# A change to a kernel

A Trainium2 kernel in raw Bass. Each change is traced through the code before it is run; then its result is given, and at the end why.

## The kernel

This version passes the check below. Parts that the changes do not touch are left out, as marked.

~~~python
import concourse.bass as bass
from concourse import mybir
from contextlib import ExitStack
F32 = mybir.dt.float32
F32R = mybir.dt.float32r
ACT = mybir.ActivationFunctionType
ALU = mybir.AluOpType
AX = mybir.AxisListType.X
P = 128
BATCH, LATENTS, DIM = 32, 64, 256
KEYS = 1601
TOK = BATCH * LATENTS
TT = TOK // P
# ... lines 14 to 23 left out
BANK = 512
# ... lines 25 to 40 left out
LN_GROUPS = TOK // BANK
GT = TT // LN_GROUPS
def nothing(engine, g):
    pass
def normalize_and_transpose(nc, tag, x_tok, xn, xn_T, ident, sp_start=None, pool_start=None,
                            pe_before=nothing, act_before=nothing, dve_before=nothing, pe_after=nothing):
# ... lines 47 to 59 left out
        block = ctx.enter_context(nc.Block())
        if sp_start is not None:
            @block.sync
            def _(sp):
                sp_start(sp)
        if pool_start is not None:
            @block.gpsimd
            def _(pool):
                pool_start(pool)
# ... lines 69 to 135 left out
        block = ctx.enter_context(nc.Block())
        @block.sync
        def _(sp):
            sp.dma_start(s.x_tok[:, :, :], d.x.rearrange("(t p) d -> p t d", p=P)).then_inc(loaded, 16)
            sp.wait_ge(loaded, 16)
        @block.gpsimd
        def _(pool):
            nc.gpsimd.memset(s.ident[:, :], 0.0).then_inc(filled, 1)
            pool.wait_ge(filled, 1)
            nc.gpsimd.affine_select(out=s.ident[:, :], in_=s.ident[:, :], compare_op=ALU.not_equal, fill=1.0,
                                    base=0, pattern=[[-1, P]], channel_multiplier=1).then_inc(filled, 1)
def project_queries(nc, d, s, xn_T):
    with ExitStack() as ctx:
# ... lines 149 to 153 left out
        banks = [ctx.enter_context(nc.psum_tensor(f"q_bank{i}", [P, BANK], F32)) for i in range(4)]
        loaded = ctx.enter_context(nc.semaphore("q_loaded"))
        mask_made = ctx.enter_context(nc.semaphore("mask_made"))
        hi_made = ctx.enter_context(nc.semaphore("weights_hi_made"))
        projected = ctx.enter_context(nc.semaphore("q_projected"))
        copied = ctx.enter_context(nc.semaphore("q_copied"))
        block = ctx.enter_context(nc.Block())
        @block.sync
        def _(sp):
            for dst, src in ((wq, d.W_Q), (wk, d.W_K), (wv, d.W_V)):
                sp.dma_start(dst[:, :, :], src.rearrange("(k p) n -> p k n", p=P)).then_inc(loaded, 16)
            sp.dma_start(bq[:, :], column_tiles(d.b_Q), allow_slow_non_contiguous=True).then_inc(loaded, 16)
            sp.dma_start(s.bk[:, :], column_tiles(d.b_K), allow_slow_non_contiguous=True).then_inc(loaded, 16)
        @block.gpsimd
        def _(pool):
            nc.gpsimd.memset(s.one[:, :], 1.0)
            nc.gpsimd.memset(tile_mask[:, :], 1.0).then_inc(mask_made, 1)
            pool.wait_ge(mask_made, 1)
            nc.gpsimd.affine_select(out=tile_mask[:, :], in_=tile_mask[:, :], compare_op=ALU.is_ge,
                                    fill=0.0, base=0, pattern=[[-HD, HPM]], channel_multiplier=1) \
                .then_inc(mask_made, 1)
            pool.wait_ge(mask_made, 2)
            nc.gpsimd.affine_select(out=tile_mask[:, :], in_=tile_mask[:, :], compare_op=ALU.is_ge,
                                    fill=0.0, base=HD - 1, pattern=[[HD, HPM]], channel_multiplier=-1) \
                .then_inc(mask_made, 1)
            pool.wait_ge(mask_made, 3)
            nc.gpsimd.tensor_tensor(s.head_mask[:, :], tile_mask[:, 0:HPG], tile_mask[:, HPG:HPM], ALU.add) \
                .then_inc(mask_made, 1)
# ... lines 182 to 202 left out
        def _(pe):
            pe.wait_ge(loaded, 80)
            n = 0
            for m in range(KD):
                for c in range(TOK // BANK):
                    if n >= 4:
                        pe.wait_ge(copied, 2 * (n - 3))
                    for k in range(KD):
                        last = nc.tensor.matmul(banks[n % 4][:, :], wq[:, k, m * P:(m + 1) * P],
                                                xn_T[:, k, c * BANK:(c + 1) * BANK],
                                                start=(k == 0), stop=(k == KD - 1))
                    last.then_inc(projected, 1)
                    n += 1
        @block.scalar
        def _(act):
            n = 0
            for m in range(KD):
                for c in range(TOK // BANK):
                    act.wait_ge(projected, n + 1)
                    for g in (2 * m, 2 * m + 1):
                        natural, other = lo_side(g), hi_side(g)
                        nc.scalar.activation(s.queries[natural, g, c * BANK:(c + 1) * BANK], banks[n % 4][natural, :],
                                             ACT.Identity, bias=bq[natural, m:m + 1]).then_inc(copied, 1)
                    n += 1
# ... lines 227 to 252 left out
        def sb(name, shape, dt=F32):
            return ctx.enter_context(nc.sbuf_tensor(name, shape, dt))
        def sem(name):
            return ctx.enter_context(nc.semaphore(name))
# ... lines 257 to 291 left out
        block = ctx.enter_context(nc.Block())
        NC = len(CHUNKS)
        n_v = sum(u is not None and u[0] == "v" for u in UNITS)
        pairs = (batches - 1) // 2
# ... lines 296 to 303 left out
        def _(sp):
            def load(b):
                for c, (start, size) in enumerate(CHUNKS):
                    g = b * NC + c
                    if not isinstance(b, int) or g >= 2:
                        sp.wait_ge(lo_split, g - 1)
                    sp.dma_start(s.ctx_whole[c % 2][:, :, 0:size],
                                 d.ctx_T[bass.ds(b, 1), :, start:start + size]
                                 .rearrange("a (k p) s -> p (a k) s", p=P)).then_inc(ctx_loaded[c % 2], 16)
            load(0)
            with sp.Fori(1, batches) as b:
                load(b)
# ... lines 316 to 335 left out
            def split(b, c):
                n = even(CHUNKS[c][1])
                pool.wait_ge(hi_split, b * NC + c + 1)
                nc.gpsimd.tensor_tensor(ctx_lo[c % 2][:, :, 0:n], s.ctx_whole[c % 2][:, :, 0:n],
                                        ctx_hi[c % 2][:, :, 0:n].bitcast(F32), ALU.subtract).then_inc(lo_split, 1)
# ... lines 341 to 376 left out
            def split(b, c):
                g = b * NC + c
                n = even(CHUNKS[c][1])
                dve.wait_ge(ctx_loaded[c % 2], (b * (NC // 2) + c // 2 + 1) * 16)
                if not isinstance(b, int) or g >= 2:
                    before = LAST_OF_CHUNK[c - 2] + (NU if c >= 2 else 0)
                    dve.wait_ge(unit_done, (b - 1) * NU + before + 1)
                nc.vector.tensor_copy(ctx_hi[c % 2][:, :, 0:n], s.ctx_whole[c % 2][:, :, 0:n]) \
                    .then_inc(hi_split, 1)
# ... lines 386 to 613 left out
    def sb(name, shape, dt=F32):
        return ctx.enter_context(nc.sbuf_tensor(name, shape, dt))
# ... lines 616 to 623 left out
def attention_output(nc, d, s, xn, xn_T):
    with ExitStack() as ctx:
        def sb(name, shape, dt=F32):
            return ctx.enter_context(nc.sbuf_tensor(name, shape, dt))
        def sem(name):
            return ctx.enter_context(nc.semaphore(name))
        G = HEADS // 4
        SPREAD_RING, OUTS_RING = 2, 3
# ... lines 632 to 641 left out
        spread = [ctx.enter_context(nc.psum_tensor(f"o_spread{i}", [P, PAIR, G * LATENTS], F32)) for i in range(SPREAD_RING)]
        outs = [ctx.enter_context(nc.psum_tensor(f"o_outs{i}", [P, BANK], F32)) for i in range(OUTS_RING)]
        loaded, cleared, sums_loaded = sem("o_loaded"), sem("o_cleared"), sem("o_sums_loaded")
# ... lines 645 to 648 left out
        projected, added, bias_added = sem("o_projected"), sem("o_added"), sem("o_bias_added")
# ... lines 650 to 663 left out
        def act_start(act):
            act.dma_start(bo[:, :], d.b_O.rearrange("(a n) -> a n", a=1).to_broadcast([P, DIM])).then_inc(loaded, 16)
            act.wait_ge(cleared, 2)
            for j in range(4):
                rows = slice(32 * j, 32 * j + HD)
# ... lines 669 to 679 left out
        def pool_start(pool):
# ... lines 681 to 685 left out
            nc.gpsimd.affine_select(out=row_of[:, :, :], in_=row_of[:, :, :], compare_op=ALU.not_equal, fill=1.0,
                                    base=0, pattern=[[-1, P], [0, 32]], channel_multiplier=1) \
# ... lines 688 to 692 left out
        def spread_inverses(pe, c):
            for t in range(CT * c, CT * (c + 1)):
                if t >= SPREAD_RING:
                    pe.wait_ge(divided, t + 1 - SPREAD_RING)
                for i in range(PAIR):
                    b = PAIR * t + i
                    last = nc.tensor.matmul(spread[t % SPREAD_RING][:, i, :],
# ... lines 700 to 702 left out
        def project(pe, c):
            pe.wait_ge(biased, G * (c + 1))
            for t in range(CT * c, CT * (c + 1)):
                if t >= OUTS_RING:
                    pe.wait_ge(added, t + 1 - OUTS_RING)
                for g in range(G):
                    last = nc.tensor.matmul(outs[t % OUTS_RING][:, 0:DIM], mixed_T[:, g, t * P:(t + 1) * P], wo[:, g, :],
# ... lines 710 to 745 left out
BC_COLS = 96
NCH = TOK // BANK
def ssm_weights(nc, ctx, s):
    def sb(name, shape):
        return ctx.enter_context(nc.sbuf_tensor(name, shape, F32))
# ... lines 751 to 773 left out
def ssm_projections(nc, d, s, xn_T):
    with ExitStack() as ctx:
        def sb(name, shape, dt=F32):
            return ctx.enter_context(nc.sbuf_tensor(name, shape, dt))
        def sem(name):
            return ctx.enter_context(nc.semaphore(name))
        BANKS, RING, ZRING = 8, 6, 4
# ... lines 781 to 786 left out
        banks = [ctx.enter_context(nc.psum_tensor(f"s_bank{i}", [P, BANK], F32)) for i in range(BANKS)]
        cleared, filled = sem("s_cleared"), sem("s_filled")
# ... lines 789 to 794 left out
        block = ctx.enter_context(nc.Block())
# ... lines 796 to 799 left out
        def _(sp):
            sp.wait_ge(xp_done, NCH)
            for i in range(2):
                sp.dma_start(d.bc[i, :, :], xp[32 * (i + 1):32 * (i + 1) + STATE, :]).then_inc(bc_stored, 16)
            for n in range(PIECES):
                m, cols = piece(n)
                sp.wait_ge(z_done, n + 1)
                sp.dma_start(d.z[m, :, cols], z[n % ZRING][:, :]).then_inc(z_stored[n % ZRING], 16)
            for i in range(ZRING):
                sp.wait_ge(z_stored[i], 16 * PIECES // ZRING)
            sp.wait_ge(bc_stored, 32)
        @block.gpsimd
        def _(pool):
            def lose(n):
                m, cols = piece(n)
                pool.wait_ge(rounded, n + 1)
                nc.gpsimd.tensor_tensor(lost[n % RING][:, :], s.delta[:, m, cols], lost[n % RING][:, :],
                                        ALU.subtract).then_inc(lost_ready, 1)
            for n in range(RING):
                lose(n)
            for n in range(PIECES):
                m, cols = piece(n)
                pool.wait_ge(dt_done, n + 1)
                nc.gpsimd.tensor_tensor(s.dtx[:, m, cols], s.delta[:, m, cols], s.xs[:, m, cols], ALU.mult)
                if n + RING < PIECES:
                    lose(n + RING)
        @block.tensor
        def _(pe):
# ... lines 828 to 838 left out
            def from_tokens(n, m, cols):
                out = bank(n)
                for k in range(KD):
                    last = nc.tensor.matmul(out[:, :], s.win[:, k, m * P:(m + 1) * P], xn_T[:, k, cols],
# ... lines 843 to 846 left out
            for c in range(NCH):
# ... lines 848 to 850 left out
                for k in range(KI):
                    last = nc.tensor.matmul(out[0:BC_COLS, :], s.wx[:, k, :], s.xs[:, k, cols],
# ... lines 853 to 927 left out
def ssm_scan(nc, d, s):
    with ExitStack() as ctx:
        def sb(name, shape, dt=F32):
            return ctx.enter_context(nc.sbuf_tensor(name, shape, dt))
        def sem(name):
            return ctx.enter_context(nc.semaphore(name))
# ... lines 934 to 945 left out
        y_added, y_done = sem("y_added"), sem("y_done")
        a_signed, wout_loaded = sem("a_signed"), sem("wout_loaded")
        block = ctx.enter_context(nc.Block())
# ... lines 949 to 979 left out
        def _(act):
            act.wait_ge(a_signed, 1)
            act.wait_ge(da_cut, KI)
            for half in range(HALVES):
                def decay(n, par, r):
                    for k in range(KI):
                        at_least(act, h_done, r + k + 1 - KI)
                        nc.scalar.activation(by_batch(da[k])[:, :, 1:],
                                             by_batch(s.delta[:, k, half * HALF:(half + 1) * HALF])[:, :, 1:],
                                             ACT.Exp, scale=s.a[:, k, bass.ds(n, 1)]).then_inc(da_done, 1)
                each_state(act, half, decay)
        @block.gpsimd
        def _(pool):
            for i in range(KI):
                nc.gpsimd.memset(by_batch(da[i])[:, :, 0:1], 0.0).then_inc(da_cut, 1)
            for half in range(HALVES):
                def terms(n, par, r):
                    pool.wait_ge(b_loaded[par], loads(half, n, par))
                    for k in range(KI):
                        at_least(pool, h_done, r + k + 1 - KI)
                        nc.gpsimd.tensor_tensor(dbx[k], s.dtx[:, k, half * HALF:(half + 1) * HALF],
                                                b_all[par][:, :], ALU.mult).then_inc(dbx_done, 1)
                each_state(pool, half, terms)
        @block.vector
        def _(dve):
            def scan(r, k):
# ... lines 1006 to 1008 left out
                nc.vector.tensor_tensor_scan(h[k][:, :], da[k], dbx[k], 0.0,
                                             ALU.mult, ALU.add).then_inc(h_done, 1)
# ... lines 1011 to 1017 left out
            nc.vector.tensor_scalar(s.a[:, :, :], s.a[:, :, :], -1.0, None, ALU.mult).then_inc(a_signed, 1)
            dve.wait_ge(da_cut, KI)
            for half in range(HALVES):
# ... lines 1021 to 1029 left out
                for k in range(KI):
# ... lines 1031 to 1034 left out
                    nc.vector.scalar_tensor_tensor(yk, s.xs[:, k, cols], s.dp[:, k:k + 1], y[k][:, :],
                                                   ALU.mult, ALU.add).then_inc(y_added, 1)
                    dve.wait_ge(y_added, out + 1)
                    dve.wait_ge(z_loaded[out % 2], 16 * (out // 2 + 1))
                    nc.vector.tensor_tensor(yk, yk, z[out % 2][:, :], ALU.mult).then_inc(y_done, 1)
        @block.tensor
        def _(pe):
            for half in range(HALVES):
                def add_up(n, par, r):
                    for k in range(KI):
# ... lines 1045 to 1047 left out
                        for c in range(HALF // BANK):
                            cols = slice(c * BANK, (c + 1) * BANK)
                            last = nc.tensor.matmul(y[k][:, cols], s.ident[:, :], hc[k % 2][:, cols],
                                                    start=(isinstance(n, int) and n == 0),
                                                    stop=(isinstance(n, int) and n == STATE - 1))
                        last.then_inc(summed, 1)
# ... lines 1054 to 1058 left out
def at_least(engine, semaphore, value):
    if not isinstance(value, int) or value > 0:
        engine.wait_ge(semaphore, value)
def ssm_output(nc, d, s, xn, xn_T, logits_bank):
    with ExitStack() as ctx:
        RING = 3
        banks = [ctx.enter_context(nc.psum_tensor(f"out_bank{i}", [P, BANK], F32)) for i in range(RING)]
        rw = ctx.enter_context(nc.sbuf_tensor("rw", [P, KD, EXPERTS], F32))
        rw_loaded = ctx.enter_context(nc.semaphore("rw_loaded"))
        projected = ctx.enter_context(nc.semaphore("out_projected"))
        added = ctx.enter_context(nc.semaphore("out_added"))
        bias_added = ctx.enter_context(nc.semaphore("out_bias_added"))
# ... lines 1071 to 1076 left out
        def pe_before(pe, g):
            for t in range(g * GT, (g + 1) * GT):
                if t >= RING:
                    pe.wait_ge(added, t + 1 - RING)
                for k in range(KI):
                    last = nc.tensor.matmul(banks[t % RING][:, 0:DIM], s.y[:, k, t * P:(t + 1) * P], s.wout[:, k, :],
                                            start=(k == 0), stop=(k == KI - 1))
                last.then_inc(projected, 1)
# ... lines 1085 to 1090 left out
        def dve_before(dve, g):
            for t in range(g * GT, (g + 1) * GT):
                dve.wait_ge(bias_added, t + 1)
                dve.wait_ge(projected, t + 1)
                nc.vector.tensor_tensor(s.x_tok[:, t, :], s.x_tok[:, t, :], banks[t % RING][:, 0:DIM], ALU.add) \
                    .then_inc(added, 1)
            dve.wait_ge(added, (g + 1) * GT)
        normalize_and_transpose(nc, "ln3", s.x_tok, xn, xn_T, s.ident, sp_start=sp_start, pool_start=pool_start,
                                pe_before=pe_before, dve_before=dve_before, pe_after=pe_after)
# ... lines 1100 to 1108 stand in the diff
        def sem(name):
            return ctx.enter_context(nc.semaphore(name))
        E = EXPERTS
        zeros = sb("zeros", [P, DIM])
# ... lines 1113 to 1121 left out
        before = sb("before", [P, TT, E, E])
        same = sb("same", [P, TT, E, E])
# ... lines 1124 to 1131 left out
        passed = sb("passed", [P, BLOCKS, E])
        block_f = sb("block_f", [P, BLOCKS])
# ... lines 1134 to 1146 stand in the diff
        chosen_ready = sem("chosen_ready")
        counted = sem("r_counted")
        block = ctx.enter_context(nc.Block())
# ... lines 1150 to 1159 stand in the diff
            nc.gpsimd.memset(earlier[:, :], 1.0).then_inc(made, 1)
            nc.gpsimd.memset(lower[:, :, :], 1.0).then_inc(made, 1)
            nc.gpsimd.memset(ones[:, :], 1.0).then_inc(made, 1)
            pool.wait_ge(made, 3)
            nc.gpsimd.affine_select(out=earlier[:, :], in_=earlier[:, :], compare_op=ALU.is_gt, fill=0.0,
                                    base=0, pattern=[[1, P]], channel_multiplier=-1).then_inc(made, 1)
            nc.gpsimd.affine_select(out=lower[:, :, :], in_=lower[:, :, :], compare_op=ALU.is_gt, fill=0.0,
                                    base=0, pattern=[[1, E], [-1, E]], channel_multiplier=0).then_inc(made, 1)
            nc.gpsimd.iota(fill_levels[:, :], pattern=[[SLOTS, MAX_NB]], base=0, channel_multiplier=0,
# ... lines 1169 to 1182 stand in the diff
            nc.scalar.activation(coef[:, :, :], coef[:, :, :], ACT.Exp).then_inc(exped, 1)
        @block.vector
        def _(dve):
            done = [0]
            def then(instruction):
                done[0] += 1
                instruction.then_inc(step, 1)
                dve.wait_ge(step, done[0])
            def over(a, shape):
                axes = "p t e" if len(a.shape) == 3 else "p t"
                return a.rearrange(f"{axes[:-1]}({axes[-1]} a) -> {axes} a", a=1).to_broadcast(shape)
            def across(a, shape):
                if len(a.shape) == 3:
                    return a.rearrange("p t (a e) -> p t a e", a=1).to_broadcast(shape)
# ... lines 1197 to 1203 stand in the diff
            nc.vector.tensor_tensor(coef[:, :, :], L, over(top[:, :], te), ALU.subtract).then_inc(shifted, 1)
            nc.vector.tensor_tensor(before[:, :, :, :], across(L, tee), over(L, tee), ALU.is_gt)
            then(nc.vector.tensor_tensor(same[:, :, :, :], across(L, tee), over(L, tee), ALU.is_equal))
            then(nc.vector.tensor_tensor(same[:, :, :, :], same[:, :, :, :],
                                         lower[:, :, :].rearrange("p (a i) j -> p a i j", a=1).to_broadcast(tee), ALU.mult))
# ... lines 1209 to 1233 left out
            then(nc.vector.tensor_scalar(start[:, :], start[:, :], float(SLOTS), None, ALU.mult))
            then(nc.vector.tensor_tensor(place[:, :, :], counts[:, 0:TT, :], across(start[:, :], te), ALU.add))
            then(nc.vector.tensor_tensor(place[:, :, :], place[:, :, :],
                                         prefix_bank[:, :].rearrange("p (t e) -> p t e", e=E), ALU.add))
            FAR = float(BLOCKS * SLOTS)
# ... lines 1239 to 1250 stand in the diff
        def sem(name):
            return ctx.enter_context(nc.semaphore(name))
# ... lines 1253 to 1263 left out
        rows = [sb(f"rows{i}", [P, ST, DIM]) for i in range(2)]
# ... lines 1265 to 1267 left out
        h_hi = sb("h_hi", [P, KF, SLOTS], F32R)
        h_lo = sb("h_lo", [P, KF, SLOTS], F32R)
        y = [sb(f"y_out{i}", [P, ST, DIM]) for i in range(2)]
        up = [ctx.enter_context(nc.psum_tensor(f"up{i}", [P, BANK], F32)) for i in range(QUARTERS)]
# ... lines 1272 to 1278 stand in the diff
        w1_hi_done, w1_split, w2_hi_done, w2_split = (
            sem("w1_hi_done"), sem("w1_split"), sem("w2_hi_done"), sem("w2_split"))
        b1_chosen = sem("b1_chosen")
        rows_turned, x_hi_done, x_split = sem("rows_turned"), sem("x_hi_done"), sem("x_split")
        up_done, gelu_done, h_hi_done, h_split = sem("up_done"), sem("gelu_done"), sem("h_hi_done"), sem("h_split")
# ... lines 1284 to 1290 stand in the diff
                body(i * 2 + 2, 0, True)
                body(i * 2 + 3, 1, True)
            for j in range(2 * pairs + 2, BLOCKS):
                body(j, j % 2, j + 1 < BLOCKS)
        @block.sync
        def _(sp):
            def load(j, par, more):
                e = sp.value_load(s.block_expert[0:1, bass.ds(j, 1)], min_val=0, max_val=EXPERTS - 1)
                at_least(sp, w1_split, j - 1)
                at_least(sp, w2_split, j - 1)
                sp.dma_start(w1[par][:, :, :], d.w1_T[bass.ds(e, 1), :, :].rearrange("a (k p) f -> p (a k) f", p=P)) \
# ... lines 1302 to 1332 stand in the diff
                if part == 0:
                    dve.wait_ge(w_loaded[par], (j - par) * 16 + 32)
                    at_least(dve, down_done, (j - 1) * ST)
# ... lines 1336 to 1341 left out
                elif part == 2:
                    dve.wait_ge(w2_hi_done, j + 1)
                    nc.vector.tensor_tensor(w2_lo[par][:, :, :], w2[par][:, :, :], w2_hi[par][:, :, :].bitcast(F32),
                                            ALU.subtract).then_inc(w2_split, 1)
                else:
# ... lines 1347 to 1353 stand in the diff
                    nc.vector.tensor_copy(h_hi[:, part, :], hidden[:, part, :]).then_inc(h_hi_done, 1)
                    dve.wait_ge(h_hi_done, j * QUARTERS + q + 1)
                    nc.vector.tensor_tensor(h_lo[:, part, :], hidden[:, part, :], h_hi[:, part, :].bitcast(F32),
                                            ALU.subtract).then_inc(h_split, 1)
# ... lines 1358 to 1368 stand in the diff
            each_block(dve, compute)
        @block.scalar
        def _(act):
# ... lines 1372 to 1381 stand in the diff
                    q, i = divmod(f, FQ)
                    if i == 0:
                        act.wait_ge(up_done, j * QUARTERS + q + 1)
                    nc.scalar.activation(hidden[:, f, :], up[q][:, i * SLOTS:(i + 1) * SLOTS], ACT.Gelu,
# ... lines 1386 to 1402 stand in the diff
                        last = nc.tensor.transpose(turned[:, (k * ST + t) * P:(k * ST + t + 1) * P],
                                                   rows[par][:, t, k * P:(k + 1) * P], s.ident[:, :])
                last.then_inc(rows_turned, 1)
            def compute(j, par, more):
                pe.wait_ge(w1_split, j + 1)
                pe.wait_ge(x_split, j + 1)
                for f in range(KF):
# ... lines 1410 to 1415 left out
                    for n, (w, x, k) in enumerate(parts):
                        last = nc.tensor.matmul(up[q][:, i * SLOTS:(i + 1) * SLOTS], w[par][:, k, cols], x[par][:, k, :],
                                                start=(n == 0), stop=(n == len(parts) - 1))
                    if i == FQ - 1:
                        last.then_inc(up_done, 1)
# ... lines 1421 to 1424 left out
                for f in range(KF):
# ... lines 1426 to 1428 left out
                    for t in range(ST):
                        for n, (h, w) in enumerate(((h_hi, w2_hi), (h_hi, w2_lo), (h_lo, w2_hi))):
                            last = nc.tensor.matmul(down[t][:, 0:DIM], h[:, f, t * P:(t + 1) * P], w[par][:, f, :],
                                                    start=(f == 0 and n == 0), stop=(f == KF - 1 and n == 2))
                        if f == KF - 1:
                            last.then_inc(down_done, 1)
            turn(0, 0)
# ... lines 1436 to 1470 stand in the diff
            return ctx.enter_context(nc.sbuf_tensor(name, shape, dt))
        x_tok, ident = sb("x_tok", [P, TT, DIM]), sb("ident", [P, P])
        with ExitStack() as inner:
# ... lines 1474 to 1476 left out
            with ExitStack() as first:
                xn_T = first.enter_context(nc.sbuf_tensor("xn_T1", [P, KD, TOK], F32))
                xn = first.enter_context(nc.sbuf_tensor("xn1", [P, TT, DIM], F32))
                normalize_and_transpose(nc, "ln1", x_tok, xn, xn_T, ident)
                project_queries(nc, d, s, xn_T)
            attention(nc, d, s)
# ... lines 1483 to 1489 stand in the diff
                inner.enter_context(nc.sbuf_tensor("dp", [P, KI], F32))
            ssm_weights(nc, inner, s)
            xn_T = inner.enter_context(nc.sbuf_tensor("xn_T", [P, KD, TOK], F32))
            attention_output(nc, d, s, xn, xn_T)
            s.xs = inner.enter_context(nc.sbuf_tensor("xs", [P, KI, TOK], F32))
            with ExitStack() as scanned:
# ... lines 1496 to 1500 left out
                s.dbx = [xn[:, 4 * k:4 * k + 4, :].rearrange("p t n -> p (t n)") for k in range(KI)]
                s.wout = s.win[:, 0, :].rearrange("p (k n) -> p k n", k=KI)
                s.bout = s.win[:, 1, 0:DIM]
# ... lines 1504 to 1511 stand in the diff
    names = dict(W_Q="xattn_W_Q", b_Q="xattn_b_Q", W_K="xattn_W_K", b_K="xattn_b_K", W_V="xattn_W_V",
# ... lines 1513 to 1523 left out
def build(nc, shapes):
    def array(name):
        return nc.dram_tensor(f"in_{name}", shapes[name], F32, kind="ExternalInput").ap()
# ... lines 1527 to 1534 left out
    d.w1_T, d.b1_T, d.w2_T, d.b2 = array("w1_T"), array("b1_T"), array("w2_T"), array("b2")
# ... lines 1536 to 1543 stand in the diff
    import concourse.bacc as bacc
    from concourse.bass_utils import run_bass_kernel_spmd
# ... lines 1546 to 1550 left out
~~~

## The check

Each version is built for the chip and then run in the instruction-level simulator with its race detector on. The run must end, and the outputs must be finite and agree with the reference within bounds. A version can fail by a data race, a semaphore race, a deadlock, NaN or inf, wrong values, a read of memory that it has not written, or a refusal by the build. The simulator fills memory that was never written with NaN and refuses most reads of bytes that still belong to an earlier tile.

## Change 1, to the kernel above

~~~diff
--- before.py
+++ after.py
@@ -1100,9 +1100,10 @@
 SLOTS = 256
 BLOCKS = (2 * TOK + EXPERTS * (SLOTS - 1)) // SLOTS
 ST = SLOTS // P
+SLOT_TILES = BLOCKS * ST
 MAX_NB = TOK // SLOTS
 U32 = mybir.dt.uint32
-def route(nc, d, s, logits_bank):
+def route(nc, d, s, xn, logits_bank):
     with ExitStack() as ctx:
         def sb(name, shape, dt=F32):
             return ctx.enter_context(nc.sbuf_tensor(name, shape, dt))
@@ -1134,13 +1135,24 @@
         place = sb("place", [P, TT, E])
         masked = sb("masked", [P, TT, E])
         hit = sb("hit", [P, TT, E])
-        row_f = sb("row_f", [P, TT])
+        slot = sb("slot", [P, 2 * TT])
+        tile_starts = sb("tile_starts", [P, SLOT_TILES + 1])
+        reached = sb("reached", [P, 2 * TT, SLOT_TILES + 1])
+        in_tile = sb("in_tile", [P, 2 * TT, SLOT_TILES])
+        tile_count = sb("tile_count", [P, 2 * TT])
+        in_row = sb("in_row", [P, 2 * TT, P])
+        row_index = sb("row_index", [P, P])
+        token_row = sb("token_row", [P, 2 * TT])
+        empty_row = sb("empty_row", [P, 1])
+        empty = sb("empty", [P, SLOT_TILES])
+        slots_bank = ctx.enter_context(nc.psum_tensor("slots_bank", [P, SLOT_TILES], F32))
         prefix_bank = ctx.enter_context(nc.psum_tensor("r_prefix", [P, TT * E], F32))
         total_bank = ctx.enter_context(nc.psum_tensor("r_total", [P, TT * E], F32))
         loaded = sem("r_loaded")
         made = sem("r_made")
         zeros_made = sem("r_zeros_made")
-        cleared = sem("rows_cleared")
+        rows_stored = sem("rows_stored")
+        in_tile_ready, in_row_ready, slots_found = sem("in_tile_ready"), sem("in_row_ready"), sem("slots_found")
         step = sem("r_step")
         shifted = sem("r_shifted")
         exped = sem("r_exp")
@@ -1150,10 +1162,12 @@
         @block.sync
         def _(sp):
             sp.dma_start(rb[:, :], d.router_b.rearrange("(a e) -> a e", a=1).to_broadcast([P, E])).then_inc(loaded, 16)
+            for i in range(2):
+                sp.dma_start(d.rows[0:2 * TOK, :].rearrange("(t p i) n -> p t i n", p=P, i=2)[:, :, i, :], xn[:, :, :]) \
+                    .then_inc(rows_stored, 16)
             sp.wait_ge(zeros_made, 1)
-            sp.dma_start(d.rows.rearrange("(s p) n -> p s n", p=P),
-                         zeros[:, :].rearrange("p (a n) -> p a n", a=1).to_broadcast([P, BLOCKS * ST, DIM])) \
-                .then_inc(cleared, 16)
+            sp.dma_start(d.rows[2 * TOK:2 * TOK + P, :], zeros[:, :]).then_inc(rows_stored, 16)
+            sp.wait_ge(rows_stored, 48)
         @block.gpsimd
         def _(pool):
             nc.gpsimd.memset(zeros[:, :], 0.0).then_inc(zeros_made, 1)
@@ -1169,14 +1183,28 @@
                            allow_small_or_imprecise_dtypes=True).then_inc(made, 1)
             nc.gpsimd.iota(block_index[:, :], pattern=[[1, BLOCKS]], base=0, channel_multiplier=0,
                            allow_small_or_imprecise_dtypes=True).then_inc(made, 1)
-            pool.wait_ge(cleared, 16)
+            nc.gpsimd.iota(tile_starts[:, :], pattern=[[P, SLOT_TILES + 1]], base=0, channel_multiplier=0,
+                           allow_small_or_imprecise_dtypes=True).then_inc(made, 1)
+            nc.gpsimd.iota(row_index[:, :], pattern=[[1, P]], base=0, channel_multiplier=0,
+                           allow_small_or_imprecise_dtypes=True).then_inc(made, 1)
+            nc.gpsimd.iota(token_row[:, :].rearrange("p (i t) -> p i t", i=2), pattern=[[1, 2], [2 * P, TT]], base=1,
+                           channel_multiplier=2, allow_small_or_imprecise_dtypes=True).then_inc(made, 1)
+            nc.gpsimd.iota(empty_row[:, :], pattern=[[0, 1]], base=2 * TOK + 1, channel_multiplier=1,
+                           allow_small_or_imprecise_dtypes=True).then_inc(made, 1)
         @block.tensor
         def _(pe):
-            pe.wait_ge(made, 7)
+            pe.wait_ge(made, 11)
             pe.wait_ge(chosen_ready, 1)
             flat = chosen[:, :, :].rearrange("p t e -> p (t e)")
             nc.tensor.matmul(prefix_bank[:, :], earlier[:, :], flat, start=True, stop=True)
             nc.tensor.matmul(total_bank[:, :], ones[:, :], flat, start=True, stop=True).then_inc(counted, 1)
+            pe.wait_ge(in_tile_ready, 1)
+            for a in range(2 * TT):
+                if a % 8 == 0:
+                    pe.wait_ge(in_row_ready, a // 8 + 1)
+                last = nc.tensor.matmul(slots_bank[:, :], in_row[:, a, :], in_tile[:, a, :],
+                                        start=(a == 0), stop=(a == 2 * TT - 1))
+            last.then_inc(slots_found, 1)
         @block.scalar
         def _(act):
             act.wait_ge(shifted, 1)
@@ -1197,7 +1225,7 @@
                 return a.rearrange("p (a e) -> p a e", a=1).to_broadcast(shape)
             tee, te = [P, TT, E, E], [P, TT, E]
             dve.wait_ge(loaded, 16)
-            dve.wait_ge(made, 7)
+            dve.wait_ge(made, 11)
             L = logits[:, :, :]
             then(nc.vector.tensor_tensor(L, logits_bank[:, :].rearrange("p (t e) -> p t e", e=E), across(rb[:, :], te), ALU.add))
             then(nc.vector.tensor_reduce(top[:, :], L, AX, ALU.max))
@@ -1239,12 +1267,29 @@
             for i, (away, pick) in enumerate(((FAR, ALU.min), (-FAR, ALU.max))):
                 then(nc.vector.tensor_scalar(masked[:, :, :], chosen[:, :, :], -away, away, ALU.mult, ALU.add))
                 then(nc.vector.tensor_tensor(masked[:, :, :], masked[:, :, :], place[:, :, :], ALU.add))
-                then(nc.vector.tensor_reduce(row_f[:, :], masked[:, :, :], AX, pick))
-                nc.vector.tensor_copy(s.row[:, i, :], row_f[:, :])
-                then(nc.vector.tensor_tensor(hit[:, :, :], masked[:, :, :], over(row_f[:, :], te), ALU.is_equal))
+                slot_i = slot[:, i * TT:(i + 1) * TT]
+                then(nc.vector.tensor_reduce(slot_i, masked[:, :, :], AX, pick))
+                then(nc.vector.tensor_tensor(hit[:, :, :], masked[:, :, :], over(slot_i, te), ALU.is_equal))
                 then(nc.vector.tensor_tensor(hit[:, :, :], hit[:, :, :], coef[:, :, :], ALU.mult))
-                then(nc.vector.tensor_reduce(s.weight[:, i, :], hit[:, :, :], AX, ALU.add))
-def experts(nc, d, s, xn):
+                nc.vector.tensor_reduce(s.weight[:, i, :], hit[:, :, :], AX, ALU.add)
+            at = [P, 2 * TT, SLOT_TILES + 1]
+            then(nc.vector.tensor_tensor(reached[:, :, :], over(slot[:, :], at), across(tile_starts[:, :], at), ALU.is_ge))
+            nc.vector.tensor_reduce(tile_count[:, :], reached[:, :, :], AX, ALU.add)
+            then(nc.vector.tensor_tensor(in_tile[:, :, :], reached[:, :, 0:SLOT_TILES], reached[:, :, 1:SLOT_TILES + 1],
+                                         ALU.subtract))
+            then(nc.vector.scalar_tensor_tensor(slot[:, :], tile_count[:, :], -float(P), slot[:, :], ALU.mult, ALU.add))
+            nc.vector.tensor_scalar(slot[:, :], slot[:, :], float(P), None, ALU.add).then_inc(step, 1)
+            done[0] += 1
+            nc.vector.tensor_tensor(in_tile[:, :, :], in_tile[:, :, :],
+                                    over(token_row[:, :], [P, 2 * TT, SLOT_TILES]), ALU.mult).then_inc(in_tile_ready, 1)
+            dve.wait_ge(step, done[0])
+            for a in range(0, 2 * TT, 8):
+                nc.vector.tensor_tensor(in_row[:, a:a + 8, :], over(slot[:, a:a + 8], [P, 8, P]),
+                                        across(row_index[:, :], [P, 8, P]), ALU.is_equal).then_inc(in_row_ready, 1)
+            dve.wait_ge(slots_found, 1)
+            then(nc.vector.tensor_scalar(empty[:, :], slots_bank[:, :], 0.0, empty_row[:, 0:1], ALU.is_equal, ALU.mult))
+            nc.vector.scalar_tensor_tensor(s.slot_row[:, :], slots_bank[:, :], -1.0, empty[:, :], ALU.add, ALU.add)
+def experts(nc, d, s):
     with ExitStack() as ctx:
         def sb(name, shape, dt=F32):
             return ctx.enter_context(nc.sbuf_tensor(name, shape, dt))
@@ -1272,7 +1317,9 @@
         turned = ctx.enter_context(nc.psum_tensor("turned", [P, BANK], F32))
         down = [ctx.enter_context(nc.psum_tensor(f"down{i}", [P, BANK], F32)) for i in range(ST)]
         biases_loaded = sem("biases_loaded")
-        scattered = sem("scattered")
+        rows_in = [sb(f"rows_in{i}", [P, ST], U32) for i in range(2)]
+        rows_out = [sb(f"rows_out{i}", [P, ST], U32) for i in range(2)]
+        rows_in_chosen = sem("rows_in_chosen")
         w_loaded = [sem(f"w_loaded{i}") for i in range(2)]
         rows_loaded = [sem(f"rows_loaded{i}") for i in range(2)]
         y_stored = [sem(f"y_stored{i}") for i in range(2)]
@@ -1284,7 +1331,7 @@
         down_done, y_done = sem("down_done"), sem("y_done2")
         block = ctx.enter_context(nc.Block())
         def each_block(engine, body):
-            pairs = (BLOCKS - 3) // 2
+            pairs = (BLOCKS - 5) // 2
             body(0, 0, True)
             body(1, 1, True)
             with engine.Fori(0, pairs) as i:
@@ -1302,31 +1349,40 @@
                     .then_inc(w_loaded[par], 16)
                 sp.dma_start(w2[par][:, :, :], d.w2_T[bass.ds(e, 1), :, :].rearrange("a (k p) n -> p (a k) n", p=P)) \
                     .then_inc(w_loaded[par], 16)
-                if isinstance(j, int) and j == 0:
-                    sp.wait_ge(scattered, 16 * 2 * TT)
-                at_least(sp, rows_turned, j - 1)
-                sp.dma_start(rows[par][:, :, :], d.rows[bass.ds(j * SLOTS, SLOTS), :]
-                             .rearrange("(t p) n -> p t n", p=P)).then_inc(rows_loaded[par], 16)
             sp.dma_start(b1_all[:, :, :], d.b1_T.rearrange("e p k -> p e k")).then_inc(biases_loaded, 16)
             sp.dma_start(b2_all[:, :, :], d.b2.rearrange("(a e) n -> a e n", a=1).to_broadcast([P, EXPERTS, DIM])) \
                 .then_inc(biases_loaded, 16)
             each_block(sp, load)
+        def is_block(j):
+            return not isinstance(j, int) or j < BLOCKS
         @block.gpsimd
         def _(pool):
-            def split(j, par, more):
+            def gather(j, par):
+                pool.wait_ge(rows_in_chosen, j + 1)
+                at_least(pool, rows_turned, j - 1)
+                for t in range(ST):
+                    nc.gpsimd.indirect_dma_start(rows[par][:, t, :], None, d.rows,
+                                                 bass.IndirectOffsetOnAxis(rows_in[par][:, t:t + 1], 0)) \
+                        .then_inc(rows_loaded[par], 16)
+            def split(j, par):
                 pool.wait_ge(w1_hi_done, j + 1)
                 nc.gpsimd.tensor_tensor(w1_lo[par][:, :, :], w1[par][:, :, :], w1_hi[par][:, :, :].bitcast(F32),
                                         ALU.subtract).then_inc(w1_split, 1)
-            def scatter(t):
-                for i in range(2):
-                    nc.gpsimd.indirect_dma_start(d.rows, bass.IndirectOffsetOnAxis(s.row[:, i, t:t + 1], 0),
-                                                 xn[:, t, :], None).then_inc(scattered, 16)
-            for t in range(TT // 2):
-                scatter(t)
-            split(0, 0, True)
-            for t in range(TT // 2, TT):
-                scatter(t)
-            each_block(pool, lambda j, par, more: None if isinstance(j, int) and j == 0 else split(j, par, more))
+            def store(j, par, more):
+                if more:
+                    split(j + 1, 1 - par)
+                if is_block(j + 2):
+                    gather(j + 2, par)
+                pool.wait_ge(y_done, (j + 1) * ST)
+                for t in range(ST):
+                    nc.gpsimd.indirect_dma_start(d.results, bass.IndirectOffsetOnAxis(rows_out[par][:, t:t + 1], 0),
+                                                 y[par][:, t, :], None).then_inc(y_stored[par], 16)
+            gather(0, 0)
+            gather(1, 1)
+            split(0, 0)
+            each_block(pool, store)
+            for par in range(2):
+                pool.wait_ge(y_stored[par], 16 * ST * ((BLOCKS + 1 - par) // 2))
         @block.vector
         def _(dve):
             def prepare(j, par, part):
@@ -1347,7 +1403,11 @@
                     dve.wait_ge(x_hi_done, j + 1)
                     nc.vector.tensor_tensor(x_lo[par][:, :, :], turned[:, :].rearrange("p (k n) -> p k n", k=KD),
                                             x_hi[par][:, :, :].bitcast(F32), ALU.subtract).then_inc(x_split, 1)
+            def choose_rows_in(j, par):
+                nc.vector.tensor_copy(rows_in[par][:, :], s.slot_row[:, bass.ds(j * ST, ST)]).then_inc(rows_in_chosen, 1)
             def compute(j, par, more):
+                if is_block(j + 2):
+                    choose_rows_in(j + 2, par)
                 for q in range(QUARTERS):
                     dve.wait_ge(gelu_done, (j * QUARTERS + q + 1) * FQ)
                     part = slice(q * FQ, (q + 1) * FQ)
@@ -1358,11 +1418,14 @@
                     if more:
                         prepare(j + 1, 1 - par, q)
                 e = dve.value_load(s.block_expert[0:1, bass.ds(j, 1)], min_val=0, max_val=EXPERTS - 1)
-                at_least(dve, y_stored[par], (j - par) * 8)
+                at_least(dve, y_stored[par], (j - par) // 2 * 16 * ST if isinstance(j, int) else (j - par) * (8 * ST))
+                nc.vector.tensor_copy(rows_out[par][:, :], s.slot_row[:, bass.ds(j * ST, ST)])
                 for t in range(ST):
                     dve.wait_ge(down_done, j * ST + t + 1)
                     nc.vector.tensor_tensor(y[par][:, t:t + 1, :], down[t][:, 0:DIM].rearrange("p (a n) -> p a n", a=1),
                                             b2_all[:, bass.ds(e, 1), :], ALU.add).then_inc(y_done, 1)
+            choose_rows_in(0, 0)
+            choose_rows_in(1, 1)
             dve.wait_ge(biases_loaded, 32)
             for part in range(4):
                 prepare(0, 0, part)
@@ -1372,10 +1435,6 @@
             def rows_hi(j, par):
                 act.wait_ge(rows_turned, j + 1)
                 nc.scalar.copy(x_hi[par][:, :, :], turned[:, :].rearrange("p (k n) -> p k n", k=KD)).then_inc(x_hi_done, 1)
-            def store(j, par):
-                act.wait_ge(y_done, (j + 1) * ST)
-                act.dma_start(d.results[bass.ds(j * SLOTS, SLOTS), :].rearrange("(t p) n -> p t n", p=P), y[par][:, :, :]) \
-                    .then_inc(y_stored[par], 16)
             def compute(j, par, more):
                 act.wait_ge(b1_chosen, j + 1)
                 for f in range(KF):
@@ -1386,17 +1445,12 @@
                                          bias=b1[par][:, f:f + 1]).then_inc(gelu_done, 1)
                 if more:
                     rows_hi(j + 1, 1 - par)
-                if not isinstance(j, int) or j > 0:
-                    store(j - 1, 1 - par)
             rows_hi(0, 0)
             each_block(act, compute)
-            store(BLOCKS - 1, (BLOCKS - 1) % 2)
-            for par in range(2):
-                act.wait_ge(y_stored[par], 16 * ((BLOCKS + 1 - par) // 2))
         @block.tensor
         def _(pe):
             def turn(j, par):
-                pe.wait_ge(rows_loaded[par], (j - par) * 8 + 16)
+                pe.wait_ge(rows_loaded[par], (j - par) * (8 * ST) + 16 * ST)
                 at_least(pe, x_split, j)
                 for k in range(KD):
                     for t in range(ST):
@@ -1436,35 +1490,34 @@
             each_block(pe, compute)
 def combine(nc, d, s):
     with ExitStack() as ctx:
-        RING = 8
-        fetched = [ctx.enter_context(nc.sbuf_tensor(f"fetched{i}", [P, DIM], F32)) for i in range(RING)]
-        fetched_sem = [ctx.enter_context(nc.semaphore(f"fetched_sem{i}")) for i in range(RING)]
+        fetched = [ctx.enter_context(nc.sbuf_tensor(f"fetched{g}", [P, GT, 2, DIM], F32)) for g in range(LN_GROUPS)]
+        fetched_sem = [ctx.enter_context(nc.semaphore(f"fetched_sem{g}")) for g in range(LN_GROUPS)]
         added = ctx.enter_context(nc.semaphore("c_added"))
         stored = ctx.enter_context(nc.semaphore("stored"))
         block = ctx.enter_context(nc.Block())
-        @block.gpsimd
-        def _(pool):
-            for n in range(2 * TT):
-                t, i = divmod(n, 2)
-                at_least(pool, added, n - RING + 1)
-                nc.gpsimd.indirect_dma_start(fetched[n % RING][:, :], None, d.results,
-                                             bass.IndirectOffsetOnAxis(s.row[:, i, t:t + 1], 0)) \
-                    .then_inc(fetched_sem[n % RING], 16)
+        results = d.results[0:2 * TOK, :].rearrange("(t p i) n -> p t (i n)", p=P, i=2)
+        @block.sync
+        def _(sp):
+            for g in range(LN_GROUPS):
+                sp.dma_start(fetched[g][:, :, :, :].rearrange("p t i n -> p t (i n)"), results[:, g * GT:(g + 1) * GT, :]) \
+                    .then_inc(fetched_sem[g], 16)
+            for g in range(LN_GROUPS):
+                sp.wait_ge(added, 2 * GT * (g + 1))
+                sp.dma_start(d.out[g * BANK:(g + 1) * BANK, :].rearrange("(t p) n -> p t n", p=P),
+                             s.x_tok[:, g * GT:(g + 1) * GT, :]).then_inc(stored, 16)
+            sp.wait_ge(stored, 16 * LN_GROUPS)
         @block.vector
         def _(dve):
-            for n in range(2 * TT):
-                t, i = divmod(n, 2)
-                dve.wait_ge(fetched_sem[n % RING], 16 * (n // RING + 1))
-                at_least(dve, added, n)
-                nc.vector.scalar_tensor_tensor(s.x_tok[:, t, :], fetched[n % RING][:, :], s.weight[:, i, t:t + 1],
-                                               s.x_tok[:, t, :], ALU.mult, ALU.add).then_inc(added, 1)
-        @block.sync
-        def _(sp):
-            for t in range(0, TT, 4):
-                sp.wait_ge(added, 2 * (t + 4))
-                sp.dma_start(d.out[t * P:(t + 4) * P, :].rearrange("(t p) n -> p t n", p=P), s.x_tok[:, t:t + 4, :]) \
-                    .then_inc(stored, 16)
-            sp.wait_ge(stored, 16 * (TT // 4))
+            for g in range(LN_GROUPS):
+                dve.wait_ge(fetched_sem[g], 16)
+                for i in range(2):
+                    if i > 0:
+                        dve.wait_ge(added, 2 * GT * g + GT)
+                    for t in range(GT):
+                        x = s.x_tok[:, g * GT + t, :]
+                        nc.vector.scalar_tensor_tensor(x, fetched[g][:, t, i, :],
+                                                       s.weight[:, i, g * GT + t:g * GT + t + 1], x,
+                                                       ALU.mult, ALU.add).then_inc(added, 1)
 def perceiver(nc, d):
     with ExitStack() as ctx:
         def sb(name, shape, dt=F32):
@@ -1483,7 +1536,7 @@
         s = Names()
         s.x_tok, s.ident = x_tok, ident
         xn = sb("xn", [P, TT, DIM])
-        s.row, s.weight = sb("row", [P, 2, TT], U32), sb("weight", [P, 2, TT])
+        s.weight, s.slot_row = sb("weight", [P, 2, TT]), sb("slot_row", [P, BLOCKS * ST], U32)
         s.block_expert = sb("block_expert", [P, BLOCKS], U32)
         with ExitStack() as inner:
             s.a, s.dp = inner.enter_context(nc.sbuf_tensor("a", [P, KI, STATE], F32)), \
@@ -1504,8 +1557,8 @@
                 ssm_scan(nc, d, s)
             logits_bank = inner.enter_context(nc.psum_tensor("logits_bank", [P, TT * EXPERTS], F32))
             ssm_output(nc, d, s, xn, xn_T, logits_bank)
-            route(nc, d, s, logits_bank)
-        experts(nc, d, s, xn)
+            route(nc, d, s, xn, logits_bank)
+        experts(nc, d, s)
         combine(nc, d, s)
 def laid_out(inputs):
     import numpy as np
@@ -1536,8 +1589,8 @@
     d.mixed = nc.dram_tensor("scratch_mixed", (BATCH, P, DIM), F32).ap()
     d.z = nc.dram_tensor("scratch_z", (KI, P, TOK), F32).ap()
     d.bc = nc.dram_tensor("scratch_bc", (2, STATE, TOK), F32).ap()
-    d.rows = nc.dram_tensor("scratch_rows", (BLOCKS * SLOTS, DIM), F32).ap()
-    d.results = nc.dram_tensor("scratch_results", (BLOCKS * SLOTS, DIM), F32).ap()
+    d.rows = nc.dram_tensor("scratch_rows", (2 * TOK + P, DIM), F32).ap()
+    d.results = nc.dram_tensor("scratch_results", (2 * TOK + P, DIM), F32).ap()
     d.out = nc.dram_tensor("out", (TOK, DIM), F32, kind="ExternalOutput").ap()
     perceiver(nc, d)
 def kernel(**inputs):
~~~

### Trace

1. Hunks in order.
 - route constants and signature: `SLOT_TILES`, `xn` passed in.
 - route buffers: `slot`, `tile_starts`, `reached`, `in_tile`, `tile_count`, `in_row`, `row_index`, `token_row`, `empty_row`, `empty`; PSUM `slots_bank`; semaphores `rows_stored`, `in_tile_ready`, `in_row_ready`, `slots_found`.
 - route SP: `xn` goes to `d.rows` twice, zeros to its last P rows.
 - route Pool: four iotas, the `cleared` wait removed. PE: `made` 11, 32 matmuls. DVE: `slot`, `in_tile`, `in_row`, `s.slot_row`.
 - experts: `rows_in`, `rows_out`, `rows_in_chosen`; `pairs` uses BLOCKS - 5; SP loses the row load; Pool gathers and scatters; ACT loses `store`; new `rows_loaded` and `y_stored` counts.
 - combine: four plain loads replace the gathers.
 - perceiver and build: `s.row` becomes `s.slot_row`; the scratch arrays shrink to 2*TOK + P rows.

2. `made`. The increments are three memsets, two `affine_select`, two old iotas and four new ones: 3 + 2 + 2 + 4 = 11. PE and DVE both wait for 11, so every iota table is written before its first read. The removed `cleared` wait protected the old scatters into `d.rows`, which are gone too.

3. Row numbering. TT is 16. `token_row` uses base 1, pattern [[1, 2], [256, 16]] and channel multiplier 2, giving 1 + 2p + i + 256t at column i*16 + t. `slot[:, i * TT:(i + 1) * TT]` has the same column order. The SP view "(t p i) n" puts token t*128 + p, choice i, at row 256t + 2p + i, the same number less one. Combine uses the same view and `s.weight[:, i, ...]`, so the maps agree.

4. Slot arithmetic. For slot 300, `reached` is 1 at starts 0, 128, 256, so `tile_count` is 3 and `in_tile` is 1 only at tile 2. Then slot becomes 300 - 384 = -84, plus 128 is 44, and 256 + 44 = 300. Slot 0 gives count 1, -128, 0. The extra start at SLOT_TILES*P gives 0 for the last tile's right edge. Each slot has at most one token, so the sum over 32 matmuls holds one number of at most 4096, or zero. Whether fp32 matmuls return it exactly is not stated in full, but 1 times a 13-bit integer should be.

5. Empty slots. `empty_row` is 4097 + p, `empty` is that where the sum is zero, and -1 + 4097 + p = 4096 + p lies inside 2*TOK + P. These `d.rows` rows receive zeros, and SP ends on `rows_stored` 48, so gathers meet no unwritten row.

6. Same-engine hazards in route DVE. `tile_count` has no increment, but the next `then` waits on a later instruction of the strict FIFO, the same shape as `before` followed by `then(... same ...)`. Is `slot` read too early by `in_row`? `dve.wait_ge(step, done[0])` follows the final add, and `done[0]` was raised by hand. `in_tile` is scaled before its increment, and PE waits for it. The groups a = 0, 8, 16, 24 wait for 1, 2, 3, 4, matching four increments.

7. PSUM. Could `slots_bank` share a bank with a neighbour? Even then, prefix and total are consumed by DVE before `in_tile_ready`, and until `slots_found` DVE touches only SBUF. Only a=0 has start set, and no other group is open. The final DVE ops each take one PSUM tensor input. The Trainium skill permits a PSUM read of any dtype by VectorE. Output to U32 goes to SBUF.

8. Space. `in_row` is 16 KiB; `reached` and `in_tile` are 32 * SLOT_TILES * 4 bytes or so each. The scan stage's buffers are released by then. The total cannot be formed from the printed lines. Combine holds 32 KiB of `fetched` beside little else.

9. Block loop. EXPERTS is not printed; with 8, BLOCKS = 6136 // 256 = 23, pairs = 9, dynamic j covers 2..19 and j = 20, 21, 22 are static. Dynamic `is_block` returns True, and 19 + 2 = 21 is in range. For even BLOCKS = 22, pairs = 8 and the largest dynamic j is 17, also safe.

10. `rows_in[par]` reuse. `compute(j)` overwrites the indices of block j. Has gather j finished? DVE has already run `prepare(j)` part 3, which waited for `x_hi_done` j + 1, behind `rows_turned` j + 1, behind `rows_loaded`. Ordered. `rows[par]` is guarded by `rows_turned` >= j - 1.

11. Counts. A gather adds 32; `turn(j)` waits (j - par)*16 + 32: j=0 32, j=2 64, j=22 384, which is 12 even blocks. `y_stored` before block j needs (j - par)*16: j=2 32, j=4 64. Finals are 32*12 and 32*11. The next increments of each semaphore come only after its wait has been met, so no wait can be filled by a later DMA.

12. `rows_out`. The copy is unsignalled, but it precedes the `y_done` increments on DVE's FIFO, and Pool waits for both increments before it scatters. The `y_stored` wait precedes the overwrite.

13. Deadlock? Pool's `store(j)` runs split(j+1), gather(j+2), then the `y_done` wait. split(j+1) needs `w1_hi_done` from `prepare` inside DVE `compute(j)`, driven by block j's gelu. gather(j+2) needs `choose_rows_in`, at the head of `compute(j)`, and `turn(j)`. PE's turn(j+1) needs gather(j+1), issued in `store(j-1)` before its `y_done` wait; gathers 0 and 1 are issued up front. No cycle shows. Prepare lines 1336 to 1341 and PE lines 1421 to 1424 are left out.

14. Duplicate destinations. Within one scatter the 128 indices are distinct: tokens differ and empties use 4096 + p. Across scatters, several tiles send empties to the same row 4096 + p, and the two of one block have no wait between them. The Trainium skill says two DMAs on one queue are not ordered, so which write wins is unknown. Combine reads only `d.results[0:2 * TOK, :]`, so values cannot suffer. Whether the race detector resolves indirect destinations to rows is not shown. The earlier scatters into `d.rows` were likewise unwaited but touched disjoint rows, so they do not settle it. This stays open.

15. Combine. Each group makes 8 increments; the second choice waits 8g + 4, after the first four adds, and SP waits 8(g + 1) before storing 512 rows. Each `fetched` buffer has its own semaphore. All 4096 rows were scattered, and Pool's final waits cover the scatters before the block ends.

16. Weighing. Indices, counts, reuse and liveness all close. The riskiest new access is the scatter to `d.results`: its real rows are unique and closed by the final `pool.wait_ge(y_stored[par], ...)`, while the trash rows are written more than once without order but never read. A report of a data race there is the main danger; a pass is the likelier forecast.

Verdict before the run: it passes the check (chance of passing: 69 in 100).

### Result

The version failed with a data race.

~~~text
RaceCondition: Single-core race (core 0)
WRITE(scratch_results) without proper synchronization with prior op WRITE(scratch_results) that updates y_stored1 to 48, but this WRITE only waited on y_stored1 >= 32. Both are SDMA packets (numbered per (queue, engine) ring, over the whole run, in the order their producers registered them): prior is packet #18 on SWDGE queue 0 (qPoolDynamic) engine 0; current is packet #19 on SWDGE queue 0 (qPoolDynamic) engine 0: same ring (engine 0), but no packet from #18 up to (not including) #19 carries DMB or WB, and a bit on the later packet itself orders nothing before it. Remedy: DMB or WB on the ear [cut]
Prior Instruction I-8115 :  PL DMACopy out=[dt.float32@scratch_results_set:[[256, 4224], [1, 256]]] in=[dt.float32@y_out1_set:[[512, 128], [1, 256]], dt.uint32@rows_out1_set:[[2, 128], [1, 1]], R[Pool_last_index_8113]] queue=qPoolDynamic mode=Copy oob_is_err=True cce_op=AluOpType.bypass single_packet=False ant_dge_precooked=False  update:S[y_stored1]+=16
Current Instruction I-8118 :  PL DMACopy out=[dt.float32@scratch_results_set:[[256, 4224], [1, 256]]] in=[dt.float32@y_out1_set+256:[[512, 128], [1, 256]], dt.uint32@rows_out1_set+1:[[2, 128], [1, 1]], R[Pool_last_index_8116]] queue=qPoolDynamic mode=Copy oob_is_err=True cce_op=AluOpType.bypass single_packet=False ant_dge_precooked=False  update:S[y_stored1]+=16
~~~

## Trying a fix

Step 14 found this. Prior I-8115 raises `y_stored1` to 48 and current I-8118 waited for only 32: tiles 0 and 1 of block 3, both writing trash rows. Neighbouring blocks share those rows too, so every scatter after the first must wait for the previous one's full count.

~~~diff
--- before.py
+++ after.py
@@ -1376,4 +1376,8 @@
                 pool.wait_ge(y_done, (j + 1) * ST)
                 for t in range(ST):
+                    if t == 0:
+                        at_least(pool, y_stored[1 - par], (j + par) * (8 * ST))
+                    else:
+                        pool.wait_ge(y_stored[par], (j - par) * (8 * ST) + 16 * t)
                     nc.gpsimd.indirect_dma_start(d.results, bass.IndirectOffsetOnAxis(rows_out[par][:, t:t + 1], 0),
                                                  y[par][:, t, :], None).then_inc(y_stored[par], 16)
~~~

Block 3 now waits for `y_stored[0]` >= 64 before tile 0 and `y_stored[1]` >= 48 before tile 1; block 0 skips the first wait. All scatters form one chain, and each wait needs only an issued DMA, so no cycle arises. No later increment of a semaphore is issued before its wait. No space is added. The remaining risk is a second fault in the later blocks or in `combine`, which the run had not reached. Chance of passing: 88 in 100.

The patched version passed the check.

The pass confirms that ordering the scatters clears the report; the two new waits were not tested apart, and no chip ran it. The patch cures the fault for the check and gives up the overlap between scatters, of one block and of neighbouring ones. "every scatter after the first must wait" is too strong: by the code a spare row of its own for each empty slot would need no new wait, but it needs more rows in `d.results`. No other printed place needs mending.

## Why change 1 failed

Under this check two scatters that name one row need an order between their writes, and one ring gives none: a later packet's write comes after an earlier packet's read, not after its write. The Trainium skill, in "DMA: Bandwidth & Descriptors", leaves the completion semaphore as the means. Before the change, plain stores gave every slot its own row of `d.results`, so they needed none. By the code a chip run would keep its output, since combine reads only `d.results[0:2 * TOK, :]`; not run.

On a chip. Only the checker objects to this; by the code and the pages no harm to the result on a chip follows (not run).

The trace in hindsight. Step 14 said of the empties that "the two of one block have no wait between them". It then left the detector open, and step 16 discounted the overlap because the rows are "never read". The check fails any data race, so an unread row is no defence.

Step 14 was right that the earlier scatters do not settle the question, but they narrow it. The earlier kernel's `scatter(t)` calls wrote `d.rows` unwaited and passed, so whole-tensor footprints could not be what the detector compares. It either resolved rows or ignored indirect writes. The message reports two indirect writes, which leaves the resolving of rows.

Step 5 checked that row 4096 + p is in bounds and holds zeros for the gathers, not how many slots share it as a scatter target. `BLOCKS * SLOTS` exceeds 2 * TOK by at least (EXPERTS - 1) * 255, so with two or more experts more than 128 empties must share P spare rows. Repetition was certain, and a clash inside one block was likely. The patched version keeps the shared rows and orders the writes to them.

To carry over. When padding entries of a scatter are sent to spare rows, count the entries against the rows and check that no two unordered scatters name the same row. Data that nothing reads is still a write race under this check.
